# A change to a kernel

A Trainium2 kernel in raw Bass. Each change is traced through the code before it is run; then its result is given, and at the end why.

## The inputs

From the reference program:

~~~python
kernel_name = 'mk_recurrent_d1_jaxref_r8_36ad3b'
~~~

The reference program's inputs, by name, type and shape:

~~~text
L0_attn_X: float32 [2, 1024, 256]
L0_attn_S_n: float32 [2, 256]
L0_attn_W_Q: float32 [256, 256]
L0_attn_hh_b: float32 [256]
L0_attn_gn_weight: float32 [256]
L0_attn_gn_bias: float32 [256]
L0_ffn_Wr: float32 [32, 256]
L0_ffn_br: float32 [32]
L0_ffn_W1: float32 [32, 128, 256]
L0_ffn_W2: float32 [32, 256, 128]
L0_ffn_Ws1: float32 [256, 256]
L0_ffn_Ws2: float32 [256, 256]
~~~

## The kernel

This version passes the check below. Parts that the changes do not touch are left out, as marked.

~~~python
import numpy as np
import concourse.bass as bass
from concourse import mybir
from contextlib import ExitStack
ALU = mybir.AluOpType
ACT = mybir.ActivationFunctionType
AX = mybir.AxisListType
PE_ONLY = [mybir.EngineType.PE]
F32 = mybir.dt.float32
F16 = mybir.dt.float16
I32 = mybir.dt.int32
P = 128
B, T, D = 2, 1024, 256
KC = D // P
E, M = 32, 128
SH = 256
NS = SH // M
N = NS + E
G, EG = 8, E // 8
KG, K = 4, 6
NT = B * T // P
J = 4
NCH = NT // J
CH = J * P
NG, GW = 32, 8
ROPE = 64
WCOLS = 2 * D
WOFF = 2 * WCOLS
DENSE = (4, 2, 0, 0)
BLOCKS = [c for c in range(NCH) if DENSE[c]]
dense_tiles = lambda c: range(c * J, c * J + DENSE[c])
routed_tiles = lambda c: range(c * J + DENSE[c], (c + 1) * J)
# ... lines 33 to 38 stand in the diff
GROUPS = (TILES + J - 1) // J
tiles_of = lambda g: range(g * J, min((g + 1) * J, TILES))
WSTEP = 2
WSTEPS = N // WSTEP
WRING = 6
POOL_STEPS = 8
DVE_FIRST = 3
XRING = 8
TRING = 8
HP = 2
HRING = 4
YRING = 3
KRING = 12
OHRING = 4
GRING = 3
LEAD = 6
W_SCALE = 64.0
WQ_SCALE = 256.0
WR_SCALE = 64.0
SCALE = 2.5
MARK = 4.0
# ... lines 60 to 65 stand in the diff
    dense = [("dense", BLOCKS[0], u) for u in range(NS, N)]
    dense += [("dense", c, u) for c in BLOCKS[1:] for u in range(N)]
# ... lines 68 to 75 left out
def build(nc, x, wts, wr, br, wq, hh_b, gn, cos, sin, consts, out, xtab, ytab, gtab):
    with ExitStack() as ctx:
        def sb(name, shape, dt=F32):
            return ctx.enter_context(nc.sbuf_tensor(name, shape, dt))
        def bank(name, shape, dt=F32):
            return ctx.enter_context(nc.psum_tensor(name, shape, dt))
        def sem(name):
            return ctx.enter_context(nc.semaphore(name))
        xs = sb("xs", [P, NT, D])
# ... lines 85 to 88 left out
        sm = xn16[:, :, :, :].rearrange("p j h d -> p j (h d)").bitcast(F32)
        wst = sb("wst", [P, WRING, WSTEP, WCOLS])
        stage = wst[:, :, :, :].rearrange("p s u w -> p (s u w)")
# ... lines 92 to 98 stand in the diff
        row_id = cst[:, 3 * P:3 * P + NT]
# ... lines 100 to 103 left out
        ones16 = sb("ones16", [P, P], F16)
# ... lines 105 to 114 left out
        hbs = sb("hbs", [P, D])
        gn_sb = sb("gn_sb", [P, 4])
# ... lines 117 to 128 stand in the diff
        scratch = sb("scratch", [P, 9 * 2 * NG])
        cut = lambda at, n: scratch[:, at:at + n]
        pr = cut(0, 6 * J * G).rearrange("p (g s) -> p g s", s=6)
        masked = cut(6 * J * G, J * (E + 8)).rearrange("p (j e) -> p j e", j=J)
# ... lines 133 to 140 stand in the diff
        gmask = sb("gmask", [P, J, G])
        top_e = sb("top_e", [P, J, 8])
        wsum = sb("wsum", [P, J])
        wrec = sb("wrec", [P, J])
        gate = sb("gate", [P, NT, E])
# ... lines 146 to 151 left out
        step_sb = sb("step_sb", [E, P], F16)
        eoff = sb("eoff", [1, P], I32)
# ... lines 154 to 163 left out
        root = eq[:, 0, 0:J, :]
# ... lines 165 to 174 left out
        tp = bank("tp", [P, 2, 2 * KC, P], F16)
        hp = bank("hp", [P, HP, CH])
        yp = bank("yp", [P, 2, D])
        dp = bank("dp", [P, 2, 2, D])
        qp = bank("qp", [P, 2, D])
        sp_ = bank("sp_", [P, KC, 2, P])
        tq = yp[:, :, :].rearrange("p a d -> p (a d)").bitcast(F16).rearrange("p (t h r) -> p t h r", t=2, r=P)
        flat_q = qp[:, :, :].rearrange("p a d -> p (a d)")
        prefix = sp_[:, :, :, :].rearrange("p a b d -> p (a b d)")
        x_landed = [sem(f"x_landed{c}") for c in range(NCH)]
        consts_landed = sem("consts_landed")
        branch_landed = sem("branch_landed")
        w_landed = [sem(f"w_landed{s}") for s in range(WRING)]
        xtab_stored = sem("xtab_stored")
# ... lines 189 to 191 left out
        y_stored = [sem(f"y_stored{s}") for s in range(YRING)]
# ... lines 193 to 195 left out
        consts_ready = sem("consts_ready")
        split_ready = sem("split_ready")
        var_ready = sem("var_ready")
# ... lines 199 to 204 left out
        xh_ready = sem("xh_ready")
# ... lines 206 to 211 stand in the diff
        gt_ready = sem("gt_ready")
# ... lines 213 to 217 left out
        eid_ready = sem("eid_ready")
# ... lines 219 to 223 left out
        wlo_pool = sem("wlo_pool")
# ... lines 225 to 232 left out
        lo_dve = sem("lo_dve")
# ... lines 234 to 239 stand in the diff
        wqlo_ready = sem("wqlo_ready")
        q_ready = sem("q_ready")
        hpre_ready = sem("hpre_ready")
        hh_ready = sem("hh_ready")
        hd_ready = sem("hd_ready")
        hsq_ready = sem("hsq_ready")
        hnorm_ready = sem("hnorm_ready")
        st_ready = sem("st_ready")
# ... lines 248 to 251 left out
        UNITS, EARLY = units()
        NU = len(UNITS)
# ... lines 254 to 258 left out
            return P * (len(tiles_of(i)) if kind == "slots" else DENSE[i] if kind == "dense" else J - DENSE[i])
        pairs_of = lambda tiles: [tiles[h:h + 2] for h in range(0, len(tiles), 2)]
        leaves = {}
        for k, (kind, i, u) in enumerate(UNITS):
            if kind == "slots":
                leaves[k] = pairs_of(tiles_of(i))
            elif kind == "shared" and u == NS - 1:
                leaves[k] = pairs_of(routed_tiles(i))
        exits = [(k, h) for k in sorted(leaves) for h in range(len(leaves[k]))]
# ... lines 268 to 283 stand in the diff
        last_sm = SM_AT(PAIRS - 1)
        FINISH = [j for j in dense_tiles(BLOCKS[0])] + ROUTED + [j for c in BLOCKS[1:] for j in dense_tiles(c)]
        finish_at, after = {}, 0
# ... lines 287 to 297 left out
        pairs_at = lambda k, at: [p for p in range(PAIRS) if at(p) == k]
        by_quad = lambda a: a[:, :, :, :].rearrange("p h k (c r jj) -> p h k c r jj", c=NCH, jj=J)
        x_tile = lambda a, j: a.rearrange("n p d -> (n p) d").rearrange("(c r jj) d -> c jj r d", c=NCH, jj=J)[j // J, j % J]
        def wait_relu(engine, k):
            if k < EARLY:
                engine.wait_ge(relu_act, k + 1)
            else:
                engine.wait_ge(relu_dve, k - EARLY + 1)
        def wait_lo(engine, k):
            if k < EARLY:
                engine.wait_ge(lo_pool, k + 1)
            else:
                engine.wait_ge(lo_dve, k - EARLY + 1)
        def wait_split(engine, s):
            if s < POOL_STEPS:
# ... lines 313 to 321 stand in the diff
        def _(sp):
# ... lines 323 to 325 left out
            def load_w(s):
                if s >= WRING:
                    wait_split(sp, s - WRING)
                at = s * WSTEP * WCOLS
                sp.dma_start(wst[:, s % WRING, :, :].rearrange("p a w -> p (a w)"), wts[:, at:at + WSTEP * WCOLS])\
                  .then_inc(w_landed[s % WRING], 16)
            def store_xtab(c):
                sp.wait_ge(xlo_ready, (c + 1) * J)
                at = (c - ROUTED_CHUNKS[0]) * CH
                sp.dma_start(xtab[at:at + CH, :].rearrange("(j p) d -> p j d", p=P),
                             xn16[:, c * J:(c + 1) * J, :, :].rearrange("p j h d -> p j (h d)"))\
                  .then_inc(xtab_stored, 16)
            def load_gate(n):
                k = dense_at[n]
                if n >= GRING:
                    wait_relu(sp, dense_at[n - GRING])
                kind, c, u = UNITS[k]
                b = BLOCKS.index(c)
                sp.dma_start(gate_bc[:, n % GRING, 0:width(k)], gtab[b, u - NS, 0:width(k)].partition_broadcast(P))\
                  .then_inc(g_landed[n % GRING], 16)
# ... lines 346 to 352 stand in the diff
                if f >= J:
                    sp.wait_ge(out_stored[f % J], 16 * (f // J))
                sp.dma_start(xn[:, f % J, :], x_tile(x, FINISH[f])).then_inc(x_again[f % J], 16)
            def store_out(f):
                sp.wait_ge(rows_ready, f + 1)
                sp.dma_start(x_tile(out, FINISH[f]), xn[:, f % J, :]).then_inc(out_stored[f % J], 16)
            load_x(0)
            for dst, src in ((cst[:, :], consts), (wr_sb[:, :, :], wr), (br_sb[:, :], br)):
                sp.dma_start(dst, src).then_inc(consts_landed, 16)
            for c in range(1, NCH):
                load_x(c)
            for s in range(WRING):
                load_w(s)
# ... lines 366 to 381 stand in the diff
                load_gate(n)
            for s in range(WRING + POOL_STEPS, WSTEPS):
                load_w(s)
            sp.wait_ge(xlo_ready, NT)
# ... lines 386 to 402 left out
        def _(pool):
# ... lines 404 to 407 left out
            def low_x(c):
                for j in range(c * J, (c + 1) * J):
                    pool.wait_ge(xhi_ready, j + 1)
                    nc.gpsimd.tensor_tensor(xn16[:, j, 1, :], xn[:, j % J, :], xn16[:, j, 0, :], ALU.subtract)\
                      .then_inc(xlo_ready, 1)
            def low_w(s):
                pool.wait_ge(whi_ready, s + 1)
                for u in range(WSTEP):
                    op = nc.gpsimd.tensor_tensor(wt[:, s * WSTEP + u, 1, :], wst[:, s % WRING, u, :],
                                                 wt[:, s * WSTEP + u, 0, :], ALU.subtract)
# ... lines 418 to 455 stand in the diff
            for a in range(TILES):
# ... lines 457 to 461 left out
            for s in range(YRING):
                pool.wait_ge(y_stored[s], 16 * len(range(s, len(slot_exits), YRING)))
            pool.wait_ge(wlo_dve, WSTEPS - POOL_STEPS)
# ... lines 465 to 471 left out
        def _(act):
            def normalise(c):
                act.wait_ge(rstd_ready, c + 1)
                for j in range(c * J, (c + 1) * J):
                    if j >= J:
                        act.wait_ge(xlo_ready, j - J + 1)
                    nc.scalar.activation(xn[:, j % J, :], xs[:, j, :], ACT.Identity, scale=rstd[:, j:j + 1],
                                         bias=shift[:, j:j + 1]).then_inc(xn_ready, 1)
                    if j > c * J:
                        high_x(j - 1)
                high_x((c + 1) * J - 1)
            def high_x(j):
                act.wait_ge(xn_ready, j + 1)
                nc.scalar.activation(xn16[:, j, 0, :], xn[:, j % J, :], ACT.Copy).then_inc(xhi_ready, 1)
            def copy_x(c):
                for i in (2 * c, 2 * c + 1):
                    act.wait_ge(xt_ready, i + 1)
                    own = xh[:, :, :, 2 * i * P:(2 * i + 2) * P].rearrange("p h k (t r) -> p t (h k) r", t=2)
                    nc.scalar.activation(own, (tp if i % 2 == 0 else tq)[:, :, :, :], ACT.Copy).then_inc(xh_ready, 1)
# ... lines 491 to 497 stand in the diff
                act.wait_ge(w_landed[s % WRING], 16 * (s // WRING + 1))
                if s < POOL_STEPS:
                    nc.scalar.activation(wst[:, s % WRING, :, :], wst[:, s % WRING, :, :], ACT.Copy, scale=W_SCALE)
                    act.drain()
                    nc.scalar.activation(wt[:, s * WSTEP:(s + 1) * WSTEP, 0, :], wst[:, s % WRING, :, :], ACT.Copy)\
                      .then_inc(whi_ready, 1)
                else:
                    nc.scalar.activation(wt[:, s * WSTEP:(s + 1) * WSTEP, 0, :], wst[:, s % WRING, :, :], ACT.Copy,
                                         scale=W_SCALE).then_inc(whi_ready, 1)
            def copy_gates(b):
                n = DENSE[BLOCKS[b]]
                act.wait_ge(gt_turned, b + 1)
                if b > 0:
                    act.wait_ge(gt_stored, 16 * b)
                nc.scalar.activation(gt[:, 0:n * P].rearrange("e (r j) -> e j r", j=n),
                                     flat_q[0:E, 0:n * P].rearrange("e (j r) -> e j r", j=n), ACT.Copy)\
                  .then_inc(gt_ready, 1)
# ... lines 515 to 524 left out
            def high(k):
                act.drain()
                nc.scalar.activation(hhi[:, k % HRING, 0:width(k)], hf[:, k % HP, 0:width(k)], ACT.Copy)\
                  .then_inc(hi_done, 1)
            def copy_slots(k, h):
                own = leaves[k][h]
                act.wait_ge(t_done, own[-1] + 1)
                if own[0] >= TRING:
                    act.wait_ge(l1_done, unit_at[("slots", (own[0] - TRING) // J, 0)] + 1)
                at = own[0] % TRING
                nc.scalar.activation(xt[:, at:at + len(own), :, :], tp[:, 0:len(own), :, :], ACT.Copy)\
                  .then_inc(xt_copied, len(own))
            def leave_shared(k):
                for h, own in enumerate(leaves[k]):
# ... lines 539 to 544 stand in the diff
                    nc.scalar.activation(acc[:, own[0]:own[-1] + 1, :], dp[:, h, 0:len(own), :], ACT.Copy,
                                         scale=1.0 / W_SCALE).then_inc(sum_out, 1)
            def tanh_sum(j):
                f = FINISH.index(j)
                if j in ROUTED:
                    act.wait_ge(yk_used, K * (ROUTED.index(j) + 1))
# ... lines 551 to 554 left out
                nc.scalar.activation(tz[:, f % 2, :], acc[:, j, :], ACT.Tanh, scale=0.5).then_inc(tz_ready, 1)
# ... lines 556 to 558 left out
            nc.scalar.activation(wrhi[:, :, :], wr_sb[:, :, :], ACT.Copy, scale=WR_SCALE).then_inc(consts_ready, 1)
            nc.scalar.activation(tri16[:, :], cst[:, P:2 * P], ACT.Copy)
# ... lines 561 to 595 stand in the diff
                if k - 2 in leaves:
                    leave_shared(k - 2)
# ... lines 598 to 609 stand in the diff
                    copy_slots(k + 2, 0)
                if k < NU:
# ... lines 612 to 621 stand in the diff
                                                  scale=gn_sb[:, ch:ch + 1], bias=gn_sb[:, 2 + ch:3 + ch])
# ... lines 623 to 631 left out
        def _(pe):
# ... lines 633 to 657 left out
            def turn_gates(b):
# ... lines 659 to 665 left out
                mm.then_inc(gt_turned, 1)
            def count_before(c):
                n0, n1 = first_routed(c), first_routed(c + 1)
                pe.wait_ge(selm_ready, ROUTED_CHUNKS.index(c) + 1)
                nc.tensor.matmul(prefix[:, n0 * E:n1 * E], tri16[:, :], selm[:, n0:n1, :].rearrange("p j e -> p (j e)"),
                                 start=True, stop=False, skip_group_check=True)
                for i in range(n1 - 1):
                    first = max(i + 1, n0)
                    mm = nc.tensor.matmul(prefix[:, first * E:n1 * E], ones16[:, :],
                                          selm[:, i, :].unsqueeze(1).broadcast_to([P, n1 - first, E]),
# ... lines 676 to 682 stand in the diff
            def bases():
                pe.wait_ge(nt_ready, 1)
                nc.tensor.matmul(flat_q[:, P:P + E], ntf[:, :], tri16[0:E, 0:E], start=True, stop=True, skip_group_check=True)
                nc.tensor.matmul(flat_q[0:E, 2 * P:2 * P + 1], incl16[:, :], ntf[:, 0:1], start=True, stop=True,
                                 skip_group_check=True).then_inc(base_ready, 1)
            def experts():
                pe.wait_ge(step_ready, 1)
                nc.tensor.matmul(flat_q[0:1, 3 * P:4 * P], ones16[0:E, 0:1], step_sb[:, :], start=True, stop=True,
                                 skip_group_check=True).then_inc(eid_ready, 1)
            def place():
                for i in range(NR):
                    pe.wait_ge(one_ready, i + 1)
                    for k in range(K):
                        mm = nc.tensor.matmul(flat_q[:, 0:P], one_b[:, i % OHRING, :, k], one_a[:, i % OHRING, :, k],
                                              start=(i == 0 and k == 0), stop=(i == NR - 1 and k == K - 1),
                                              skip_group_check=True)
                    mm.then_inc(one_used, 1)
# ... lines 700 to 795 left out
            def queries(p):
# ... lines 797 to 800 left out
                for half in range(2):
                    o = qp[:, half, :]
                    cols = slice((2 * p + half) * P, (2 * p + half + 1) * P)
                    for kc in range(KC):
# ... lines 805 to 807 left out
                        mm = nc.tensor.matmul(o, lo, wqhi[:, kc, :], start=False, stop=(kc == KC - 1),
                                              skip_group_check=True)
                mm.then_inc(q_ready, 1)
            def turn_branch(p):
                pe.wait_ge(hnorm_ready, p + 1)
                if p > 0:
# ... lines 814 to 820 stand in the diff
            for c in range(NCH):
                transpose_x(2 * c)
# ... lines 823 to 853 stand in the diff
                if before == "dense":
# ... lines 855 to 859 left out
                if k + 2 < NU and UNITS[k + 2][0] == "slots":
# ... lines 861 to 880 stand in the diff
                dve.drain()
# ... lines 882 to 911 left out
                dve.drain()
# ... lines 913 to 922 stand in the diff
                nc.vector.tensor_reduce(wsum[:, :], own, AX.X, ALU.add)
                dve.drain()
                nc.vector.tensor_scalar(wsum[:, :], wsum[:, :], 1e-20, None, ALU.add)
# ... lines 926 to 935 stand in the diff
                                               wt[:, s * WSTEP:(s + 1) * WSTEP, 0, :], ALU.mult, ALU.subtract)\
                  .then_inc(wlo_dve, 1)
# ... lines 938 to 960 stand in the diff
            dve.drain()
            nc.vector.tensor_scalar(step_sb[:, :], iota[0:E, :], incl[:, 0:1], None, ALU.is_ge).then_inc(step_ready, 1)
            dve.wait_ge(prefix_ready, len(ROUTED_CHUNKS))
# ... lines 964 to 975 left out
            dve.drain()
            nc.vector.tensor_copy(fa[:, :, :], slot_a[:, :, :])
            nc.vector.tensor_copy(fb[:, :, :], slot_b[:, :, :])
            dve.wait_ge(eid_ready, 1)
            nc.vector.tensor_scalar(eoff[:, :], flat_q[0:1, 3 * P:4 * P], float(E - 1), float(WOFF), ALU.min, ALU.mult)
            dve.drain()
            nc.vector.tensor_scalar(eoff[:, :], eoff[:, :], float(NS * WOFF), None, ALU.add).then_inc(eoff_ready, 1)
            dve.wait_ge(consts_ready, 2)
            for i in range(NR):
# ... lines 985 to 995 left out
            nc.vector.tensor_copy(ids[:, :], flat_q[:, 0:P]).then_inc(ids_ready, 1)
            dve.wait_ge(wq_ready, 1)
            nc.vector.tensor_scalar(hbs[:, :], hbs[:, :], WQ_SCALE, None, ALU.mult)
            nc.vector.scalar_tensor_tensor(wqlo[:, :, :], wq_sb[:, :, :], WQ_SCALE, wqhi[:, :, :],
# ... lines 1000 to 1053 stand in the diff
                e = eq[:, 0:n, :, :]
                nc.vector.tensor_tensor(e, dest[:, i:i + n, :].unsqueeze(2).broadcast_to([P, n, K, E]),
# ... lines 1056 to 1076 left out
            def leave_slots(k, h):
                own, v = leaves[k][h], store_no[k, h]
                dve.wait_ge(l2_done, exit_no[k, h] + 1)
                if v >= YRING:
                    dve.wait_ge(y_stored[v % YRING], 16 * (v // YRING))
                elif v == 0:
                    dve.wait_ge(wlo_pool, POOL_STEPS)
                nc.vector.tensor_copy(ysb[:, v % YRING, 0:len(own), :], yp[:, 0:len(own), :]).then_inc(y_out, 1)
# ... lines 1085 to 1092 left out
            def finish(j):
# ... lines 1094 to 1097 left out
                if f == 0:
                    dve.wait_ge(sm_ready, PAIRS)
# ... lines 1100 to 1102 left out
                nc.vector.tensor_tensor(xn[:, f % J, :], acc[:, j, :], xn[:, f % J, :], ALU.add).then_inc(rows_ready, 1)
            for k in range(EARLY, END):
                if k < NU:
                    relu(k)
                if k - 2 in leaves and UNITS[k - 2][0] == "slots":
# ... lines 1108 to 1114 stand in the diff
                for c in ROUTED_CHUNKS:
                    if c not in BLOCKS and k == EARLY + 6 + c:
                        weigh(c)
                for i in range(0, NR, 2):
                    if k == WK_AT(i):
# ... lines 1120 to 1129 stand in the diff
                for j in finishing(k):
# ... lines 1131 to 1143 left out
    by_tile = lambda a: flat(a.astype(np.float32).reshape(T // P, P, ROPE).transpose(1, 0, 2))
    sign = np.tile(np.array([-1.0, 1.0]), ROPE // 2)
    rows = np.arange(P)
# ... lines 1147 to 1173 left out
~~~

## The check

Each version is built for the chip and then run in the instruction-level simulator with its race detector on. The run must end, and the outputs must be finite and agree with the reference within bounds. A version can fail by a data race, a semaphore race, a deadlock, NaN or inf, wrong values, a read of memory that it has not written, or a refusal by the build. The simulator fills memory that was never written with NaN and refuses most reads of bytes that still belong to an earlier tile.

## Change 1, to the kernel above

~~~diff
--- before.py
+++ after.py
@@ -33,6 +33,7 @@
 ROUTED = [j for c in range(NCH) for j in routed_tiles(c)]
 NR = len(ROUTED)
 ROUTED_CHUNKS = [c for c in range(NCH) if len(routed_tiles(c))]
+seeds_of = lambda b: slice(E * sum(DENSE[c] for c in BLOCKS[:b]), E * sum(DENSE[c] for c in BLOCKS[:b + 1]))
 first_routed = lambda c: sum(len(routed_tiles(i)) for i in range(c))
 PAIRS = NT // 2
 TILES = (K * P * NR + E * (P - 1)) // P
@@ -60,6 +61,7 @@
 NONE = -1.0
 MAGIC = 0x5F3759DF
 NEWTON = 3
+HALF = 4
 def units():
     early = [("dense", BLOCKS[0], u) for u in range(NS)]
     early += [("shared", c, u) for c in ROUTED_CHUNKS for u in range(NS)]
@@ -92,7 +94,9 @@
         yk = stage[:, 0:KRING * D].rearrange("p (n d) -> p n d", d=D)
         late = stage[:, KRING * D:WRING * WSTEP * WCOLS].rearrange("p (n t d) -> p n t d", t=2, d=D)
         ysb = late[:, 0:YRING]
-        hpre, hh, hd = late[:, YRING], late[:, YRING + 1], late[:, YRING + 2]
+        hpre, hh = late[:, YRING], late[:, YRING + 1]
+        gvar, grstd = late[:, YRING + 2, 0], late[:, YRING + 2, 1]
+        hd_of = lambda p: sm[:, p // J * 2 * J + p % J:p // J * 2 * J + p % J + J + 1:J, :]
         cst = sb("cst", [P, 3 * P + NT + E])
         ident = cst[:, 0:P]
         iota = cst[:, 2 * P:3 * P]
@@ -117,12 +121,13 @@
         cos_sb = sb("cos_sb", [P, T // P, ROPE])
         sin_sb = sb("sin_sb", [P, T // P, ROPE])
         xn = sb("xn", [P, J, D])
-        stats = sb("stats", [P, J, 6])
-        mv = sb("mv", [P, J, 2])
+        stats = sb("stats", [P, NT, 6])
+        mv = sb("mv", [P, NT, 2])
         rstd = sb("rstd", [P, NT])
         vare = sb("vare", [P, NT])
         power = sb("power", [P, J])
-        half_power = sb("half_power", [P, J * E])
+        gseed = sb("gseed", [P, sum(DENSE) * E])
+        gwork = sb("gwork", [P, sum(DENSE) * E])
         shift = sb("shift", [P, NT])
         th = sb("th", [P, 2, J, E])
         ss = sb("ss", [P, J, E])
@@ -133,8 +138,9 @@
         emark = cut(6 * J * G + J * (E + 8), J * (E + 8)).rearrange("p (j e) -> p j e", j=J)
         ra = cut(0, 2 * ROPE).rearrange("p (j d) -> p j d", j=2)
         rb = cut(2 * ROPE, 2 * ROPE).rearrange("p (j d) -> p j d", j=2)
-        gmean, gvar, grstd, ghalf, gnewt = (cut(4 * ROPE + i * 2 * NG, 2 * NG) for i in range(5))
-        ghalf = ghalf.bitcast(I32)
+        gmean = cut(4 * ROPE, 2 * NG)
+        gnewt = cut(4 * ROPE + 2 * NG, HALF * 2 * NG)
+        ghalf = gnewt.bitcast(I32)
         gsum = sb("gsum", [P, J, 2 * G])
         top_g = sb("top_g", [P, J, 8])
         gmark = sb("gmark", [P, J, 2 * G])
@@ -206,6 +212,7 @@
         logits_ready = sem("logits_ready")
         th_ready = sem("th_ready")
         selm_ready = sem("selm_ready")
+        picked = sem("picked")
         gate_ready = sem("gate_ready")
         groot_ready = sem("groot_ready")
         gt_turned = sem("gt_turned")
@@ -234,6 +241,7 @@
         l2_done = sem("l2_done")
         shared_out = sem("shared_out")
         y_out = sem("y_out")
+        y_act = sem("y_act")
         sum_done = sem("sum_done")
         sum_out = sem("sum_out")
         wq_ready = sem("wq_ready")
@@ -268,16 +276,21 @@
         exit_no = {kh: n for n, kh in enumerate(exits)}
         slot_exits = [kh for kh in exits if UNITS[kh[0]][0] == "slots"]
         store_no = {kh: v for v, kh in enumerate(slot_exits)}
+        exit_by_act = lambda k, h: h == 1 and UNITS[k][1] % 2 == 1 and len(leaves[k]) > 1
+        y_act_before = lambda v: sum(exit_by_act(*kh) for kh in slot_exits[:v])
         shared_no = {kh: v for v, kh in enumerate(kh for kh in exits if kh not in store_no)}
         sums = [(c, h) for c in BLOCKS for h in range(len(pairs_of(dense_tiles(c))))]
         last_of = {c: unit_at[("dense", c, N - 1)] for c in BLOCKS}
-        Q_AT = lambda p: 16 + 7 * p
+        Q_AT = lambda p: EARLY + 5 + 4 * p
         ROT_AT = lambda p: Q_AT(p) + 1
-        MEAN_AT = lambda p: Q_AT(p) + 2
-        VAR_AT = lambda p: Q_AT(p) + 3
-        TURN_AT = lambda p: Q_AT(p) + 4
-        SM_AT = lambda p: Q_AT(p) + 5
-        WK_AT = lambda i: 20 + 2 * i
+        BIAS_AT = lambda p: Q_AT(p) + 2
+        MEAN_AT = lambda p: Q_AT(p) + 3
+        VAR_AT = lambda p: Q_AT(p) + 4
+        ROOT_AT = lambda h: VAR_AT(HALF * h + HALF - 1) + 1 + (1 - h)
+        NORM_AT = lambda p: ROOT_AT(p // HALF) + 2 * NEWTON - (1 - p // HALF) + p % HALF
+        TURN_AT = lambda p: NORM_AT(p) + 1
+        SM_AT = lambda p: NORM_AT(p) + 2
+        WK_AT = lambda i: NORM_AT(HALF - 1) + 1 + i
         assert SM_AT(PAIRS - 1) < NU
         ADD_AT = unit_at[("slots", GROUPS - 1, 0)] + 5
         adds_by = lambda k: max(0, min(NR * K, (k - ADD_AT + 1) * NR * K // (NU - ADD_AT)))
@@ -313,9 +326,14 @@
                 engine.wait_ge(wlo_pool, s + 1)
             else:
                 engine.wait_ge(wlo_dve, s - POOL_STEPS + 1)
+        def wait_y(engine, v):
+            if exit_by_act(*slot_exits[v]):
+                engine.wait_ge(y_act, y_act_before(v + 1))
+            else:
+                engine.wait_ge(y_out, v + 1 - y_act_before(v + 1))
         def wait_exit(engine, n):
             if exits[n] in store_no:
-                engine.wait_ge(y_out, store_no[exits[n]] + 1)
+                wait_y(engine, store_no[exits[n]])
             else:
                 engine.wait_ge(shared_out, shared_no[exits[n]] + 1)
         @block.sync
@@ -346,7 +364,7 @@
             def store_y(k):
                 for h, own in enumerate(leaves[k]):
                     v = store_no[k, h]
-                    sp.wait_ge(y_out, v + 1)
+                    wait_y(sp, v)
                     sp.dma_start(ytab[own[0] * P:(own[-1] + 1) * P, :].rearrange("(a p) d -> p a d", p=P),
                                  ysb[:, v % YRING, 0:len(own), :]).then_inc(y_stored[v % YRING], 16)
             def load_again(f):
@@ -366,16 +384,21 @@
             for dst, src in ((wq_sb[:, :, :], wq), (hbs[:, :], hh_b.partition_broadcast(P)), (gn_sb[:, :], gn),
                              (cos_sb[:, :, :], cos), (sin_sb[:, :, :], sin)):
                 sp.dma_start(dst, src).then_inc(branch_landed, 16)
-            load_w(WRING)
-            store_xtab(1)
-            load_w(WRING + 1)
-            store_xtab(2)
-            for b in range(len(BLOCKS)):
+            def store_gates(b):
                 sp.wait_ge(gt_ready, b + 1)
                 sp.dma_start(gtab[b, :, 0:P * DENSE[BLOCKS[b]]], gt[:, 0:P * DENSE[BLOCKS[b]]]).then_inc(gt_stored, 16)
+            load_w(6)
+            store_xtab(1)
+            load_w(7)
+            store_xtab(2)
+            load_w(8)
             store_xtab(3)
-            for s in range(WRING + 2, WRING + POOL_STEPS):
+            for s in range(9, 12):
                 load_w(s)
+            store_gates(0)
+            load_w(12)
+            store_gates(1)
+            load_w(13)
             sp.wait_ge(wqlo_ready, 1)
             sp.wait_ge(gt_stored, 16 * len(BLOCKS))
             for n in range(GRING):
@@ -418,38 +441,49 @@
                 op.then_inc(wlo_pool, 1)
             def gate_root(b):
                 c = BLOCKS[b]
-                pool.wait_ge(gate_ready, c + 1)
+                pool.wait_ge(gate_ready, b + 1)
                 if b > 0:
                     pool.wait_ge(gt_turned, b)
-                n = DENSE[c]
-                nc.gpsimd.tensor_tensor(root[:, 0:n, :].rearrange("p j e -> p (j e)"),
-                                        gate[:, c * J:c * J + n, :].rearrange("p j e -> p (j e)"),
-                                        half_power[:, 0:n * E], ALU.pow).then_inc(groot_ready, 1)
+                own = gate[:, c * J:c * J + DENSE[c], :].rearrange("p j e -> p (j e)")
+                r, t = gseed[:, seeds_of(b)], gwork[:, seeds_of(b)]
+                for _ in range(NEWTON):
+                    nc.gpsimd.tensor_tensor(t, r, own, ALU.mult)
+                    pool.drain()
+                    nc.gpsimd.tensor_tensor(t, t, r, ALU.mult)
+                    pool.drain()
+                    nc.gpsimd.tensor_scalar(t, t, -0.5, 1.5, ALU.mult, ALU.add)
+                    pool.drain()
+                    nc.gpsimd.tensor_tensor(r, r, t, ALU.mult)
+                    pool.drain()
+                nc.gpsimd.tensor_tensor(root[:, 0:DENSE[c], :].rearrange("p j e -> p (j e)"), own, r, ALU.mult)\
+                  .then_inc(groot_ready, 1)
             def low_h(k):
                 pool.wait_ge(hi_done, k + 1)
                 nc.gpsimd.tensor_tensor(hlo[:, k % HRING, 0:width(k)], hf[:, k % HP, 0:width(k)],
                                         hhi[:, k % HRING, 0:width(k)], ALU.subtract).then_inc(lo_pool, 1)
             nc.gpsimd.memset(power[:, :], -0.5)
-            nc.gpsimd.memset(half_power[:, :], 0.5)
             pool.drain()
             row_rstd(0)
             row_rstd(1)
             low_x(0)
             row_rstd(2)
+            low_x(1)
             row_rstd(3)
+            low_x(2)
             low_w(0)
-            low_x(1)
-            low_w(1)
-            low_x(2)
+            low_x(3)
+            for s in range(1, 5):
+                low_w(s)
+            low_h(0)
+            low_w(5)
+            low_h(1)
             gate_root(0)
-            low_w(2)
-            low_x(3)
+            low_w(6)
+            low_h(2)
             for b in range(1, len(BLOCKS)):
                 gate_root(b)
-            low_w(3)
-            for k in range(EARLY):
-                if k % 2 == 1 and 4 + k // 2 < POOL_STEPS:
-                    low_w(4 + k // 2)
+            low_w(7)
+            for k in range(3, EARLY):
                 low_h(k)
             pool.wait_ge(ids_ready, 1)
             pool.wait_ge(xtab_stored, 16 * len(ROUTED_CHUNKS))
@@ -491,7 +525,7 @@
             def tanh_z(c):
                 act.wait_ge(logits_ready, c + 1)
                 if c >= 2:
-                    act.wait_ge(gate_ready, c - 1)
+                    act.wait_ge(picked, c - 1)
                 nc.scalar.activation(th[:, c % 2, :, :].rearrange("p j e -> p (j e)"), flat_q[:, 0:J * E], ACT.Tanh,
                                      scale=0.5 / WR_SCALE).then_inc(th_ready, 1)
             def high_w(s):
@@ -539,6 +573,12 @@
                     act.wait_ge(l2_done, exit_no[k, h] + 1)
                     nc.scalar.activation(acc[:, own[0]:own[-1] + 1, :], yp[:, 0:len(own), :], ACT.Copy,
                                          scale=1.0 / W_SCALE).then_inc(shared_out, 1)
+            def leave_slots(k, h):
+                own, v = leaves[k][h], store_no[k, h]
+                act.wait_ge(l2_done, exit_no[k, h] + 1)
+                if v >= YRING:
+                    act.wait_ge(y_stored[v % YRING], 16 * (v // YRING))
+                nc.scalar.activation(ysb[:, v % YRING, 0:len(own), :], yp[:, 0:len(own), :], ACT.Copy).then_inc(y_act, 1)
             def leave_sum(c):
                 for h, own in enumerate(pairs_of(dense_tiles(c))):
                     act.wait_ge(sum_done, BLOCKS.index(c) + 1)
@@ -561,35 +601,32 @@
             nc.scalar.activation(incl16[:, :], cst[0:E, 3 * P + NT:3 * P + NT + E], ACT.Copy)
             nc.scalar.activation(iota6[:, :, :], iota.unsqueeze(2).broadcast_to([P, P, K]), ACT.Copy).then_inc(consts_ready, 1)
             normalise(0)
+            normalise(1)
+            copy_x(0)
+            tanh_z(0)
+            normalise(2)
+            copy_x(1)
             high_w(0)
-            copy_x(0)
-            normalise(1)
-            tanh_z(0)
+            tanh_z(1)
+            normalise(3)
+            copy_x(2)
             high_w(1)
-            copy_x(1)
-            normalise(2)
-            tanh_z(1)
+            tanh_z(2)
+            copy_x(3)
             high_w(2)
-            copy_x(2)
-            normalise(3)
-            tanh_z(2)
+            tanh_z(3)
             high_w(3)
-            copy_x(3)
-            tanh_z(3)
             for k in range(EARLY):
                 relu(k)
                 act.drain()
                 square(k)
+                high(k)
+                high_w(4 + k)
                 if k == 2:
+                    copy_gates(0)
+                if k == 4:
                     for b in range(1, len(BLOCKS)):
                         copy_gates(b)
-                high(k)
-                if k == 0:
-                    copy_gates(0)
-                if k < 4:
-                    high_w(4 + k)
-                else:
-                    high_w(4 + k)
                 if k == 3:
                     act.wait_ge(branch_landed, 16 * 5)
                     nc.scalar.activation(wqhi[:, :, :], wq_sb[:, :, :], ACT.Copy, scale=WQ_SCALE).then_inc(wq_ready, 1)
@@ -598,12 +635,6 @@
             for k in range(EARLY, END):
                 if k + 1 < NU and UNITS[k + 1][0] == "slots" and len(leaves[k + 1]) > 1:
                     copy_slots(k + 1, 1)
-                for p in pairs_at(k, MEAN_AT):
-                    act.wait_ge(hpre_ready, p + 1)
-                    nc.scalar.activation(hh[:, :, :], hpre[:, :, :], ACT.Tanh, scale=1.0 / WQ_SCALE).then_inc(hh_ready, 1)
-                for p in pairs_at(k, VAR_AT):
-                    act.wait_ge(hd_ready, p + 1)
-                    nc.scalar.activation(hh[:, :, :], hd[:, :, :], ACT.Square).then_inc(hsq_ready, 1)
                 if k < NU:
                     square(k)
                 if k + 2 < NU and UNITS[k + 2][0] == "slots":
@@ -612,10 +643,17 @@
                     high(k)
                 if 4 + k < WSTEPS:
                     high_w(4 + k)
+                slots_before = k - 2 in leaves and UNITS[k - 2][0] == "slots"
+                if slots_before and exit_by_act(k - 2, 1):
+                    leave_slots(k - 2, 1)
+                for p in pairs_at(k, BIAS_AT):
+                    act.wait_ge(hpre_ready, p + 1)
+                    nc.scalar.activation(hh[:, :, :], hpre[:, :, :], ACT.Tanh, scale=1.0 / WQ_SCALE).then_inc(hh_ready, 1)
+                for p in pairs_at(k, MEAN_AT):
+                    act.wait_ge(hd_ready, p + 1)
+                    nc.scalar.activation(hh[:, :, :], hd_of(p), ACT.Square).then_inc(hsq_ready, 1)
                 for p in pairs_at(k, SM_AT):
                     act.wait_ge(st_ready, p + 1)
-                    if p == 0:
-                        act.wait_ge(xtab_stored, 16 * len(ROUTED_CHUNKS))
                     for ch in range(KC):
                         op = nc.scalar.activation(sm[:, p // J * 2 * J + ch * J + p % J, :],
                                                   sp_[:, ch, :, :].rearrange("p k t -> p (k t)"), ACT.Identity,
@@ -676,7 +714,7 @@
                                           start=False, stop=(i == n1 - 2), skip_group_check=True)
                 mm.then_inc(prefix_ready, 1)
             def count():
-                pe.wait_ge(gt_ready, len(BLOCKS))
+                pe.wait_ge(th_ready, NCH)
                 for i in range(NR):
                     mm = nc.tensor.matmul(flat_q[0:E, 0:1], selm[:, i, :], ones16[:, 0:1], start=(i == 0), stop=(i == NR - 1))
                 mm.then_inc(count_ready, 1)
@@ -814,7 +852,7 @@
                     pe.wait_ge(sm_ready, p)
                 for ch in range(KC):
                     for half in range(2):
-                        mm = nc.tensor.transpose(sp_[:, ch, half, :], hd[:, half, ch * P:(ch + 1) * P], ident)
+                        mm = nc.tensor.transpose(sp_[:, ch, half, :], hd_of(p)[:, half, ch * P:(ch + 1) * P], ident)
                 mm.then_inc(st_ready, 1)
             pe.wait_ge(consts_ready, 1)
             pe.wait_ge(split_ready, 1)
@@ -823,31 +861,24 @@
                 transpose_x(2 * c + 1)
                 router(c)
             for k in range(NU + 2):
+                if k == 0:
+                    pe.wait_ge(consts_ready, 2)
+                    for c in ROUTED_CHUNKS[:-1]:
+                        count_before(c)
                 if k == 1:
+                    count_before(ROUTED_CHUNKS[-1])
+                    count()
+                if k == 2:
+                    bases()
+                if k == 3:
+                    experts()
                     turn_gates(0)
-                if k == 2:
+                if k == 5:
                     for b in range(1, len(BLOCKS)):
                         turn_gates(b)
-                    pe.wait_ge(consts_ready, 2)
-                    count_before(ROUTED_CHUNKS[0])
-                if k == 3:
-                    for c in ROUTED_CHUNKS[1:-1]:
-                        count_before(c)
-                if k == 5:
-                    count_before(ROUTED_CHUNKS[-1])
-                    count()
-                if k == 6:
-                    bases()
-                if k == 7:
-                    experts()
-                if k == EARLY:
                     place()
                 if k + 1 < NU and UNITS[k + 1][0] == "slots" and len(leaves[k + 1]) > 1:
                     turn_slots(k + 1, 1)
-                for p in pairs_at(k, Q_AT):
-                    queries(p)
-                for p in pairs_at(k, TURN_AT):
-                    turn_branch(p)
                 if k < NU:
                     first(k)
                 before = UNITS[k - 2][0] if k >= 2 else ""
@@ -861,20 +892,27 @@
                     turn_slots(k + 2, 0)
                 if before == "slots" and len(leaves[k - 2]) > 1:
                     second_slots(k - 2, 1)
+                for p in pairs_at(k, Q_AT):
+                    queries(p)
+                for p in pairs_at(k, TURN_AT):
+                    turn_branch(p)
         @block.vector
         def _(dve):
-            def row_stats(c):
+            def spread(c):
                 dve.wait_ge(x_landed[c], 16)
-                for j in range(J):
-                    nc.vector.bn_stats(stats[:, j, :], xs[:, c * J + j, :])
-                dve.drain()
-                for j in range(J):
+                rows = range(c * J, (c + 1) * J)
+                for j in rows:
+                    nc.vector.bn_stats(stats[:, j, :], xs[:, j, :])
+                dve.drain()
+                for j in rows:
                     nc.vector.bn_aggr(mv[:, j, :], stats[:, j, :])
                 dve.drain()
                 cols = slice(c * J, (c + 1) * J)
-                nc.vector.tensor_scalar(vare[:, cols], mv[:, :, 1], 1e-5, None, ALU.add).then_inc(var_ready, 1)
+                nc.vector.tensor_scalar(vare[:, cols], mv[:, cols, 1], 1e-5, None, ALU.add).then_inc(var_ready, 1)
+            def shifts(c):
+                cols = slice(c * J, (c + 1) * J)
                 dve.wait_ge(root_ready, c + 1)
-                nc.vector.scalar_tensor_tensor(shift[:, cols], mv[:, :, 0], -1.0, rstd[:, cols], ALU.mult, ALU.mult)\
+                nc.vector.scalar_tensor_tensor(shift[:, cols], mv[:, cols, 0], -1.0, rstd[:, cols], ALU.mult, ALU.mult)\
                   .then_inc(rstd_ready, 1)
             def pick(c):
                 dve.wait_ge(th_ready, c + 1)
@@ -913,10 +951,8 @@
                 if c in ROUTED_CHUNKS:
                     nc.vector.tensor_scalar(selm[:, first_routed(c):first_routed(c + 1), :], emark[:, DENSE[c]:J, 0:E],
                                             MARK, None, ALU.is_ge).then_inc(selm_ready, 1)
-                op = nc.vector.scalar_tensor_tensor(gate[:, c * J:(c + 1) * J, :], emark[:, :, 0:E], MARK, ss[:, :, :],
-                                                    ALU.is_ge, ALU.mult)
-                if c not in BLOCKS:
-                    op.then_inc(gate_ready, 1)
+                nc.vector.scalar_tensor_tensor(gate[:, c * J:(c + 1) * J, :], emark[:, :, 0:E], MARK, ss[:, :, :],
+                                               ALU.is_ge, ALU.mult).then_inc(picked, 1)
             def weigh(c):
                 own = gate[:, c * J:(c + 1) * J, :]
                 dve.drain()
@@ -926,10 +962,16 @@
                 dve.drain()
                 nc.vector.reciprocal(wrec[:, :], wsum[:, :])
                 dve.drain()
-                op = nc.vector.scalar_tensor_tensor(own, own, SCALE / W_SCALE,
-                                                    wrec[:, :].unsqueeze(2).broadcast_to([P, J, E]), ALU.mult, ALU.mult)
+                nc.vector.scalar_tensor_tensor(own, own, SCALE / W_SCALE,
+                                               wrec[:, :].unsqueeze(2).broadcast_to([P, J, E]), ALU.mult, ALU.mult)
                 if c in BLOCKS:
-                    op.then_inc(gate_ready, 1)
+                    cols = seeds_of(BLOCKS.index(c))
+                    bits = gate[:, c * J:c * J + DENSE[c], :].rearrange("p j e -> p (j e)").bitcast(I32)
+                    dve.drain()
+                    nc.vector.tensor_scalar(gwork[:, cols].bitcast(I32), bits, 1, None, ALU.logical_shift_right)
+                    dve.drain()
+                    nc.vector.tensor_scalar(gseed[:, cols].bitcast(I32), gwork[:, cols].bitcast(I32), -1.0, float(MAGIC),
+                                            ALU.mult, ALU.add).then_inc(gate_ready, 1)
             def low_w(s):
                 dve.wait_ge(whi_ready, s + 1)
                 nc.vector.scalar_tensor_tensor(wt[:, s * WSTEP:(s + 1) * WSTEP, 1, :], wst[:, s % WRING, :, :], W_SCALE,
@@ -938,23 +980,29 @@
             nc.vector.memset(gsum[:, :, G:2 * G], NONE)
             nc.vector.memset(masked[:, :, E:E + 8], NONE)
             nc.vector.memset(ones16[:, :], 1.0)
-            row_stats(0)
+            spread(0)
+            shifts(0)
             dve.wait_ge(consts_ready, 1)
             nc.vector.scalar_tensor_tensor(brlo[:, :], br_sb[:, :], WR_SCALE, brhi[:, :], ALU.mult, ALU.subtract)
             nc.vector.scalar_tensor_tensor(wrlo[:, :, :], wr_sb[:, :, :], WR_SCALE, wrhi[:, :, :],
                                            ALU.mult, ALU.subtract).then_inc(split_ready, 1)
-            for c in range(1, NCH):
-                row_stats(c)
+            spread(1)
+            spread(2)
+            shifts(1)
+            spread(3)
+            shifts(2)
+            shifts(3)
             for c in range(NCH):
                 pick(c)
-                if c in BLOCKS:
-                    weigh(c)
+            weigh(BLOCKS[0])
             dve.wait_ge(count_ready, 1)
             nc.vector.tensor_scalar(cnt[:, :], flat_q[0:E, 0:1], float(P - 1), None, ALU.add)
             dve.drain()
             nc.vector.tensor_scalar(cnt[:, :], cnt[:, :], 7, None, ALU.logical_shift_right)
             dve.drain()
             nc.vector.tensor_copy(ntf[:, :], cnt[:, :].broadcast_to([E, P])).then_inc(nt_ready, 1)
+            for c in BLOCKS[1:]:
+                weigh(c)
             dve.wait_ge(base_ready, 1)
             nc.vector.tensor_copy(incl[:, :], flat_q[0:E, 2 * P:2 * P + 1])
             nc.vector.tensor_copy(base_sb[:, :], flat_q[:, P:P + E])
@@ -1000,54 +1048,56 @@
                                            ALU.mult, ALU.subtract).then_inc(wqlo_ready, 1)
             for s in range(POOL_STEPS, POOL_STEPS + DVE_FIRST):
                 low_w(s)
-            grouped = lambda a: a[:, :, :].rearrange("p j (g w) -> p (j g) w", w=GW)
-            per_group = lambda a: a[:, :].unsqueeze(2).broadcast_to([P, 2 * NG, GW])
+            grouped = lambda a: a[:, :, :].rearrange("p j (g w) -> p j g w", w=GW)
+            by_tile = lambda a: a.rearrange("p (j g) -> p j g", j=2)
+            per_group = lambda a: by_tile(a).unsqueeze(3).broadcast_to([P, 2, NG, GW])
+            of_pair = lambda p: slice(p % HALF * 2 * NG, (p % HALF + 1) * 2 * NG)
             def rotate(p):
                 dve.wait_ge(q_ready, p + 1)
-                if p == 0:
-                    dve.wait_ge(wlo_pool, POOL_STEPS)
-                else:
-                    dve.wait_ge(hh_ready, p)
                 part = p % J
                 by_pair = lambda a: a.rearrange("p j (n two) -> p j n two", two=2)
                 cs = cos_sb[:, 2 * part:2 * part + 2, :]
                 sn, rbp, qq = by_pair(sin_sb[:, 2 * part:2 * part + 2, :]), by_pair(rb[:, :, :]), by_pair(qp[:, :, 0:ROPE])
-                bias = lambda a, b: hbs[:, a:b].unsqueeze(1).broadcast_to([P, 2, b - a])
                 nc.vector.tensor_tensor(ra[:, :, :], qp[:, :, 0:ROPE], cs, ALU.mult)
                 nc.vector.tensor_tensor(rbp[:, :, :, 0], qq[:, :, :, 1], sn[:, :, :, 0], ALU.mult)
                 nc.vector.tensor_tensor(rbp[:, :, :, 1], qq[:, :, :, 0], sn[:, :, :, 1], ALU.mult)
                 dve.drain()
                 nc.vector.tensor_tensor(ra[:, :, :], ra[:, :, :], rb[:, :, :], ALU.add)
-                dve.drain()
+            def add_bias(p):
+                if p == 0:
+                    dve.wait_ge(wlo_pool, POOL_STEPS)
+                bias = lambda a, b: hbs[:, a:b].unsqueeze(1).broadcast_to([P, 2, b - a])
                 nc.vector.scalar_tensor_tensor(hpre[:, :, 0:ROPE], ra[:, :, :], 0.0, bias(0, ROPE), ALU.max, ALU.add)
                 nc.vector.scalar_tensor_tensor(hpre[:, :, ROPE:D], qp[:, :, ROPE:D], 0.0, bias(ROPE, D),
                                                ALU.max, ALU.add).then_inc(hpre_ready, 1)
             def group_mean(p):
                 dve.wait_ge(hh_ready, p + 1)
-                nc.vector.tensor_reduce(gmean[:, :], grouped(hh), AX.X, ALU.add)
-                dve.drain()
-                if p > 0:
-                    dve.wait_ge(st_ready, p)
-                nc.vector.scalar_tensor_tensor(grouped(hd), per_group(gmean), -1.0 / GW, grouped(hh), ALU.mult, ALU.add)\
-                  .then_inc(hd_ready, 1)
+                nc.vector.tensor_reduce(by_tile(gmean), grouped(hh), AX.X, ALU.add)
+                dve.drain()
+                if p == 0:
+                    dve.wait_ge(xtab_stored, 16 * len(ROUTED_CHUNKS))
+                nc.vector.scalar_tensor_tensor(grouped(hd_of(p)), per_group(gmean), -1.0 / GW, grouped(hh),
+                                               ALU.mult, ALU.add).then_inc(hd_ready, 1)
             def group_var(p):
                 dve.wait_ge(hsq_ready, p + 1)
-                nc.vector.tensor_reduce(gvar[:, :], grouped(hh), AX.X, ALU.add)
-                dve.drain()
-                nc.vector.tensor_scalar(gvar[:, :], gvar[:, :], 1.0 / GW, 1e-5, ALU.mult, ALU.add)
-                dve.drain()
-                nc.vector.tensor_scalar(ghalf[:, :], gvar[:, :].bitcast(I32), 1, None, ALU.logical_shift_right)
-                dve.drain()
-                nc.vector.tensor_scalar(grstd[:, :].bitcast(I32), ghalf[:, :], -1.0, float(MAGIC), ALU.mult, ALU.add)
-                dve.drain()
-                for _ in range(NEWTON):
-                    nc.vector.scalar_tensor_tensor(gnewt[:, :], grstd[:, :], -0.5, gvar[:, :], ALU.mult, ALU.mult)
+                nc.vector.tensor_reduce(by_tile(gvar[:, of_pair(p)]), grouped(hh), AX.X, ALU.add)
+            def group_root(step):
+                if step == 0:
+                    nc.vector.tensor_scalar(gvar, gvar, 1.0 / GW, 1e-5, ALU.mult, ALU.add)
                     dve.drain()
-                    nc.vector.tensor_tensor(gnewt[:, :], gnewt[:, :], grstd[:, :], ALU.mult)
+                    nc.vector.tensor_scalar(ghalf, gvar.bitcast(I32), 1, None, ALU.logical_shift_right)
                     dve.drain()
-                    nc.vector.scalar_tensor_tensor(grstd[:, :], gnewt[:, :], 1.5, grstd[:, :], ALU.add, ALU.mult)
+                    nc.vector.tensor_scalar(grstd.bitcast(I32), ghalf, -1.0, float(MAGIC), ALU.mult, ALU.add)
+                else:
+                    nc.vector.scalar_tensor_tensor(gnewt, grstd, -0.5, gvar, ALU.mult, ALU.mult)
                     dve.drain()
-                nc.vector.tensor_tensor(grouped(hd), grouped(hd), per_group(grstd), ALU.mult).then_inc(hnorm_ready, 1)
+                    nc.vector.tensor_tensor(gnewt, gnewt, grstd, ALU.mult)
+                    dve.drain()
+                    nc.vector.scalar_tensor_tensor(grstd, gnewt, 1.5, grstd, ALU.add, ALU.mult)
+                dve.drain()
+            def group_norm(p):
+                nc.vector.tensor_tensor(grouped(hd_of(p)), grouped(hd_of(p)), per_group(grstd[:, of_pair(p)]), ALU.mult)\
+                  .then_inc(hnorm_ready, 1)
             def slot_gates(i):
                 n = min(2, NR - i)
                 j = ROUTED[i]
@@ -1108,7 +1158,7 @@
                     leave_slots(k - 2, 0)
                 if EARLY <= k - 1 < NU:
                     low(k - 1)
-                if k - 2 in leaves and UNITS[k - 2][0] == "slots" and len(leaves[k - 2]) > 1:
+                if k - 2 in leaves and UNITS[k - 2][0] == "slots" and len(leaves[k - 2]) > 1 and not exit_by_act(k - 2, 1):
                     leave_slots(k - 2, 1)
                 if POOL_STEPS + DVE_FIRST + k - EARLY < WSTEPS:
                     low_w(POOL_STEPS + DVE_FIRST + k - EARLY)
@@ -1120,10 +1170,17 @@
                         slot_gates(i)
                 for p in pairs_at(k, ROT_AT):
                     rotate(p)
+                for p in pairs_at(k, BIAS_AT):
+                    add_bias(p)
                 for p in pairs_at(k, MEAN_AT):
                     group_mean(p)
                 for p in pairs_at(k, VAR_AT):
                     group_var(p)
+                for h in range(PAIRS // HALF):
+                    if 0 <= k - ROOT_AT(h) <= NEWTON:
+                        group_root(k - ROOT_AT(h))
+                for p in pairs_at(k, NORM_AT):
+                    group_norm(p)
                 if k < NU:
                     for n in range(adds_by(k - 1), adds_by(k)):
                         add(n)
~~~

### Trace

1. The hunks in diff order.
 - Constants: `seeds_of`, `HALF = 4`.
 - SBUF: `hpre`, `hh` stay in `late`; `gvar`, `grstd` take `late[:, YRING + 2]`; `hd` becomes `hd_of(p)` inside `sm`; `stats`, `mv` grow to NT; `half_power` goes; `gseed`, `gwork` arrive; `gmean`, `gnewt`, `ghalf` are recut in `scratch`.
 - Semaphores `picked`, `y_act`; helpers `exit_by_act`, `wait_y`; new `*_AT` steps.
 - SP: `store_y` uses `wait_y`; `store_gates(b)` moves among the weight loads.
 - Pool: `gate_root` becomes Newton steps; `low_x`, `low_w`, `low_h` are reordered.
 - ACT: `tanh_z` waits `picked`; `leave_slots` is added; normalise, copy and gate order changes.
 - PE: `count` waits `th_ready`, not `gt_ready`; `turn_gates`, `count_before`, `bases`, `experts`, `place` move, all on `flat_q` (bank `qp`) or `prefix`.
 - DVE: `spread`/`shifts`, `weigh` with seeds, batched group roots, `add_bias`.

2. Do the new cuts fit? `scratch` has 9*2*32 = 576 words. `gmean` is 256..319 and `gnewt` 320..575, so they end exactly at 576. `gvar` and `grstd` each need HALF*64 = 256 words, which is D. `gseed` is (4+2)*32 = 192 words, with `seeds_of(0)` 0..127 and `seeds_of(1)` 128..191. All fit.

3. `hd_of(p)`: p=0 gives rows 0 and 4 (0:5:4); p=3 gives 3 and 7; p=7 gives 11 and 15. These are the rows `sm` is finally written to for the same pair. `sm` overlays `xn16`, which `store_xtab` reads; `group_mean(0)` waits `xtab_stored` at 16 * len(ROUTED_CHUNKS) before the first write. `turn_branch` increments `st_ready`, and ACT waits on it before overwriting rows that PE read. That closes.

4. Gate seeds: `weigh` writes `gate`, drains, writes `gwork`, drains, writes `gseed` with `.then_inc(gate_ready, 1)`. Pool waits `gate_ready, b + 1`. The counts are 1 for block 0 and 2 for block 1, matching calls `weigh(BLOCKS[0])` then `weigh` over `BLOCKS[1:]`. Chunks 2 and 3 no longer increment. Within `gate_root` each dependent operation has a `pool.drain()`. `gwork` is written by DVE before the increment and by Pool after it. No race here.

5. `tanh_z(c)` for c>=2 reuses `th[:, c % 2]` and waits `picked, c - 1`. `picked` rises once per `pick`, after that pick's reads of `th`. c=2 waits 1 and c=3 waits 2, which suits the two slots.

6. Could the new order hang? EARLY is 2 + 3*2 = 8. ACT in k=2 stands at `copy_gates(0)` until PE reaches k=3. PE at k=2 needs `lo` of unit 0, and Pool issues `low_h(0)` and `low_h(1)` before `gate_root(0)`. PE at k=3 needs `step_ready`; DVE gets there through `count_ready` (PE k=1), `weigh(1)` and `base_ready` (PE k=2), with no printed wait on gates. `gate_root(1)` stands after `low_h(2)`, and `high(2)` precedes `copy_gates(0)` in ACT. Loads 9..11 need `wlo_pool` up to 6, and `low_w(5)` precedes `gate_root(0)`. No printed cycle appears.

7. Now `flat_q`, one 2 KiB bank of 512 fp32 per partition. At PE k=3 the code is `experts()` then `turn_gates(0)`. `experts` writes `flat_q[0:1, 3 * P:4 * P]`, columns 384..511 of partition 0, and increments `eid_ready`. DVE then does `dve.wait_ge(eid_ready, 1)` and reads the same 128 words into `eoff`. `turn_gates(0)` fills what `copy_gates(0)` reads: `flat_q[0:E, 0:n * P]` with n = DENSE[0] = 4, so partitions 0..31, columns 0..511. Partition 0, columns 384..511 is in both.

8. Does something hold `turn_gates(0)` until DVE has read? Its lines 659-665 are left out and unchanged. They cannot contain a wait on `eoff_ready` or any later DVE event: in the passing version `count` waited `gt_ready` at len(BLOCKS), which follows `turn_gates`, and `eoff` follows `count_ready` on DVE. Such a wait would have been a cycle there. The root input comes from Pool's `gate_root(0)`, which waits `gate_ready` 1, from `weigh(BLOCKS[0])`, issued on DVE before `count_ready`. Pool's earlier `low_h(1)` waits on `hi_done`, from ACT, for early units. Neither follows the `eoff` read. So nothing orders PE's write after DVE's read.

9. The removed line and the move of `turn_gates` decide it: the old order, with `pe.wait_ge(gt_ready, len(BLOCKS))` in `count`, kept all gate turning ahead of the count, bases and experts use of the bank. `th_ready, NCH` only protects the logits that `tanh_z` reads. The Trainium skill's PSUM page says a TensorE write and a VectorE read of the same bank and quadrant at once raise a collision, whichever address is touched; here even the words coincide, both in quadrant 0.

10. The same lost wait at k=5: `turn_gates(1)` is followed at once by `place()`, whose first matmul writes `flat_q[:, 0:P]` after `one_ready, 1` only. ACT's `copy_gates(1)` reads `flat_q[0:32, 0:256]` after `gt_turned, 2`. The printed DVE waits leading to `one_ready` are `eid_ready` and `consts_ready`, with some placing lines left out; none printed looks at `gt_ready`. PE may start overwriting columns 0..127 while ACT is copying. The old `count` wait covered this too.

11. Slot exits: `exit_by_act` chooses h=1 of odd groups. `wait_y` for v=3 (group 1, h=1) waits `y_act` 1; for v=2 it waits `y_out` 3. DVE skips the exits ACT takes, so each counter has one incrementing engine. This closes.

12. Weighing: `stats`, seeds, `sm` overlay and exit counters hold. The fault met first is at PE k=3: `turn_gates(0)` writes columns 384..511 of `flat_q` with no order against the `eoff` read, and the `place`/`copy_gates(1)` pair follows. The forecast is that the race detector reports conflicting accesses in the `qp` bank.

Verdict before the run: it fails with a data race (chance of passing: 6 in 100).

### Result

The version failed with a data race.

~~~text
PsumBankConflict: PSUM bank conflict (core 0): PE WRITE(qp) and the earlier DVE READ(qp) both use PSUM bank 6, partitions 0-31, and nothing orders them: the earlier instruction is DVE instruction #188 and engine PE is only synchronized with DVE instructions through #170.
Prior Instruction I-8912 : DVE TensorScalarPtr wait:S[eid_ready]>=1 out=[dt.int32@eoff_set:[[128, 1], [1, 128]]] in=[dt.float32@qp_set+384:[[512, 1], [1, 128]], 31, 1024] op0=AluOpType.min reverse0=False op1=AluOpType.mult reverse1=False apply_transpose=False is_tensor_scalar_addr=False is_scalar_tensor_tensor=False is_tensor_tensor_scan=False negate_second_output=False 
Current Instruction I-2272 :  PE Matmult wait:S[th_ready]>=4 out=[dt.float32@qp_set:[[512, 32], [1, 128]]] in=[dt.float32@cst_set:[[432, 128], [1, 128]], dt.float32@eq_set:[[384, 128], [1, 32]]] start_tensor_calc=True stop_tensor_calc=True is_transpose=True tile_size=(128, 32) tile_position=(0, 0) 
~~~

## Trying a fix

Steps 7 and 8 found it: I-8912, DVE #188, is the `eoff` read of columns 384..511; I-2272 is `turn_gates(0)`'s transpose into columns 0..127, same bank 6, partitions 0-31. PE is synchronized only through #170. Step 10's `place` slip, and `group_var(4)` overwriting `gvar` mid-root, need mending too.

~~~diff
--- before.py
+++ after.py
@@ -282,5 +282,5 @@
         sums = [(c, h) for c in BLOCKS for h in range(len(pairs_of(dense_tiles(c))))]
         last_of = {c: unit_at[("dense", c, N - 1)] for c in BLOCKS}
-        Q_AT = lambda p: EARLY + 5 + 4 * p
+        Q_AT = lambda p: EARLY + 5 + 4 * p + 2 * (p // HALF)
         ROT_AT = lambda p: Q_AT(p) + 1
         BIAS_AT = lambda p: Q_AT(p) + 2
@@ -873,8 +873,10 @@
                 if k == 3:
                     experts()
+                    pe.wait_ge(eoff_ready, 1)
                     turn_gates(0)
                 if k == 5:
                     for b in range(1, len(BLOCKS)):
                         turn_gates(b)
+                    pe.wait_ge(gt_ready, len(BLOCKS))
                     place()
                 if k + 1 < NU and UNITS[k + 1][0] == "slots" and len(leaves[k + 1]) > 1:
~~~

`eoff_ready` follows the read, and `gt_ready` at 2 follows both gate copies; neither wait closes a printed cycle. `group_root(3)` of half 0 runs at EARLY + 26, but `group_var(4)` overwrote `gvar` at EARLY + 25; it moves to EARLY + 27. `SM_AT(7)` becomes 59, from 57, still below NU. The left-out placing lines, `queries` and the finish schedule are the remaining risk, so a pass is likely but not sure. Chance of passing: 68 in 100.

The patched version failed with a data race.

~~~text
RaceCondition: Single-core race (core 0)
READ(scratch) without proper synchronization with prior op WRITE(scratch) which is DVE instruction #248, but this READ is only synchronized with DVE instructions through #247.
Prior Instruction I-9031 : DVE TensorTensor out=[dt.float32@scratch_set:[[576, 128], [1, 128]]] in=[dt.float32@scratch_set:[[576, 128], [1, 128]], dt.float32@scratch_set+128:[[576, 128], [1, 128]]] op=AluOpType.add 
Current Instruction I-9038 : DVE TensorScalarPtr wait:S[wlo_pool]>=8 out=[dt.float32@wst_set+4608:[[6144, 128], [256, 2], [1, 64]]] in=[dt.float32@scratch_set:[[576, 128], [1, 128]], 0, dt.float32@hbs_set:[[256, 128], [0, 2], [1, 64]]] op0=AluOpType.max reverse0=False op1=AluOpType.add reverse1=False apply_transpose=False is_tensor_scalar_addr=False is_scalar_tensor_tensor=True is_tensor_tensor_scan=False negate_second_output=False 
~~~

### A second try, on top of the first

The first try's waits held: PE passed the `eoff` read and `place`, and the run reached the branch, where another fault that the first one hid shows. I-9031, DVE #248, is `rotate`'s last addition into `ra`, words 0..127 of `scratch`. I-9038 is `add_bias`'s first operation, which reads `ra` into `hpre`; it is synchronized only through #247. The change split `rotate` and removed the `dve.drain()` between the two; program order on one engine, or a later step, does not complete the write. `wlo_pool` concerns Pool only. A drain at the head of `add_bias` supplies the order. Between `group_var`'s reduction into `gvar` and `group_root(0)` the old drain also went: `group_root` at step 0 gets one before its first read.

~~~diff
--- before.py
+++ after.py
@@ -1067,4 +1067,5 @@
                 nc.vector.tensor_tensor(ra[:, :, :], ra[:, :, :], rb[:, :, :], ALU.add)
             def add_bias(p):
+                dve.drain()
                 if p == 0:
                     dve.wait_ge(wlo_pool, POOL_STEPS)
@@ -1086,4 +1087,5 @@
             def group_root(step):
                 if step == 0:
+                    dve.drain()
                     nc.vector.tensor_scalar(gvar, gvar, 1.0 / GW, 1e-5, ALU.mult, ALU.add)
                     dve.drain()
~~~

Both drains stand directly before the dependent reads, so `ra` and `gvar` are complete there. A drain waits only for earlier DVE work, so it adds no count and no cycle. `group_norm` is covered already: `grstd` by the drain ending `group_root`, the deviations through `hd_ready` and `hsq_ready`. A further hidden fault in the later exits, or in left-out `queries` and finish lines, remains possible; a pass is more likely than not. Chance of passing: 76 in 100.

The patched version passed the check.

The run confirms that the patched version passes; it was not run on a chip. The waits, the `Q_AT` shift and the drain in `add_bias` cure the faults. Given up: `turn_gates(0)` waits for the `eoff` read, `place` for both gate copies, and the last four pairs come two steps later. The `place` wait, the `Q_AT` shift and the drain in `group_root` were not tested alone: no message named a fault for them, and they rest on the code. Some lines that run between `group_var` and `group_root(0)`, and some that lead to `one_ready`, are left out; an order in them would make the `group_root` drain or the `place` wait unneeded.

## Why change 1 failed

By the Trainium skill's PSUM page, a TensorE write and a VectorE read that meet in one bank and quadrant collide, whatever the columns. Before the change, the wait in `count` also put `bases`, `experts` and the read after both gate copies. On a chip an overlap raises a collision error, and later transposes of the four tiles could replace the ids before they are read.

The second fault has its own rule: the Trainium skill's VectorE page says that program order does not make a read after a write safe on that engine. The explicit `dve.drain()` had supplied this inside the undivided `rotate` and `group_var`.

The trace in hindsight. Steps 7 to 9 decided it and hold. Step 7 names the shared columns 384..511, while the message's pair meets at different columns, so bank and quadrant alone decide, as step 9 allows. Step 8 argued around left-out lines, and the result bears it out.

Step 10's second fault, `place()` against `copy_gates(1)`, was mended before any run reached it, so no message shows it. Its list of the printed DVE waits ahead of `one_ready` leaves out `count_ready`, `base_ready` and `prefix_ready`, none of which looks at `gt_ready` either.

The trace missed two things in the branch. The split of `rotate` and of `group_var` lost a drain each; a run showed the first. And `ROOT_AT(0)` was `VAR_AT(3) + 2`, so Newton steps 2 and 3 fell at `VAR_AT(4)` and one later, after `group_var(4)` had overwritten the `gvar` columns of pair 0. The patched version moves `VAR_AT(4)` past the last step; no run showed the wrong values.

To carry over. When a change reorders users of one PSUM bank and drops a wait, list what that wait ordered as a side effect, and check that every two accesses by different engines to the same bank and quadrant are ordered, even at other columns. When it splits a function in two, carry over the drain between a write and its read, unless a wait already orders them.
